# A change to a kernel

A Trainium2 kernel in raw Bass. Each change is traced through the code before it is run; then its result is given, and at the end why.

## The kernel

This version passes the check below. Parts that the changes do not touch are left out, as marked.

~~~python
import math
from contextlib import ExitStack
import numpy as np
import concourse.bass as bass
from concourse import mybir
DEBUG = None
FLAG_FROM = 0.0
F32 = mybir.dt.float32
BF16 = mybir.dt.bfloat16
F32R = mybir.dt.float32r
U32 = mybir.dt.uint32
U8 = mybir.dt.uint8
# ... lines 13 to 15 left out
P = 128
C, T, N = 16, 128, 64
L = 1024
KC = L // P
HEADS, KV, DH = 32, 8, 32
GRP = HEADS // KV
NQKV = L + 2 * KV * DH
# ... lines 23 to 29 left out
LA = L // LB
HC = 8
NCH = T // HC
def s4d_phase(nc, d, cst, s4d_out, weff_out, qbuf, wload):
    ctx = ExitStack()
    with ctx:
        sb = lambda name, shape, dt=F32: ctx.enter_context(nc.sbuf_tensor(name, shape, dt))
        sem = lambda name: ctx.enter_context(nc.semaphore(name))
# ... lines 38 to 52 left out
        TT = sb("TT", [P, 2, T])
        W1T = sb("W1T", [P, T, LA]); W2T = sb("W2T", [P, T, LA])
# ... lines 55 to 57 left out
        G = sb("G", [P, 2, HC, C, LA])
# ... lines 59 to 61 left out
        def q_at(k):
            return (NCH - 1 - k) * HC
# ... lines 64 to 68 left out
        ps = ctx.enter_context(nc.psum_tensor("ps", [P, 8, 512], F32))
        B_W = 4
        d_co = sem("d_co"); d_ba = [sem("d_ba0"), sem("d_ba1")]; d_wb = [sem("d_wb0"), sem("d_wb1")]; d_ws = [sem("d_ws0"), sem("d_ws1")]
        s_c = sem("s_c"); s_mf = sem("s_mf"); s_ws = sem("s_ws"); s_ba = sem("s_ba"); s_wfe = sem("s_wfe"); s_wm = sem("s_wm"); s_we = sem("s_we")
        s_td = sem("s_td"); s_ang1 = sem("s_ang1"); s_rnd = sem("s_rnd"); s_dr = sem("s_dr")
        d_cst = sem("d_cst"); d_par = sem("d_par"); d_x = sem("d_x"); d_st = [sem("d_st0"), sem("d_st1")]
        s_dve = sem("s_dve"); s_exp1 = sem("s_exp1"); s_rate = sem("s_rate"); s_exp2 = sem("s_exp2")
        s_ang = sem("s_ang"); s_sin = sem("s_sin"); s_xs = sem("s_xs"); s_w = sem("s_w")
        s_tr = sem("s_tr"); s_ev = sem("s_ev"); s_turn = sem("s_turn"); s_qs = sem("s_qs"); s_a1 = sem("s_a1")
        s_dec = sem("s_dec"); s_qd = sem("s_qd"); s_g1 = sem("s_g1"); s_g2 = sem("s_g2"); s_g = sem("s_g"); s_mm = sem("s_mm")
        s_st = sem("s_st")
        NB_TR = 1 + C // 4 + C // 4 + LA // 4 + LA // 4
        with nc.Block() as block:
            @block.sync
            def _(sp):
# ... lines 84 to 96 left out
                def load_block(i, half):
                    cols = bass.ds(i * P, P)
# ... lines 99 to 106 left out
                def store(i, more):
                    for par in range(2):
                        sp.wait_ge(s_st, 4 * i + 2 * par + 2)
                        dst = s4d_out[:, :, bass.ds((i * 2 + par) * HC, HC), :].rearrange("c a t b -> (c a) (t b)")
                        sp.dma_start(dst, ST[:, par, :]).then_inc(d_st[par], 16)
                        sp.wait_ge(s_we, 2 * i + par + 1)
                        sp.dma_start(weff_out[bass.ds(i, 1), :, par * 512:par * 512 + 512].rearrange("o p n -> (o p) n"), wst[:, par, :]).then_inc(d_ws[par], 16)
# ... lines 114 to 126 stand in the diff
                sp.wait_ge(d_st[1], 16 * NCH // 2)
            @block.vector
            def _(dve):
                n = [0]
                def link(ins):
# ... lines 132 to 146 left out
                link(V.tensor_scalar(u[:, :], th[:, :], ROUND, ROUND, ALU.add, ALU.subtract))
                link(V.tensor_tensor(th[:, :], th[:, :], u[:, :], ALU.subtract))
# ... lines 149 to 153 left out
                link(V.tensor_scalar(u[:, :], t128[:, :], ROUND, ROUND, ALU.add, ALU.subtract))
                link(V.tensor_tensor(t128[:, :], t128[:, :], u[:, :], ALU.subtract))
# ... lines 156 to 159 left out
                link(V.tensor_scalar(tmp[:, :, :, :], ang[:, :, :, :], ROUND, ROUND, ALU.add, ALU.subtract))
                V.tensor_tensor(ang[:, :, :, :], ang[:, :, :, :], tmp[:, :, :, :], ALU.subtract).then_inc(s_ang, 1)
# ... lines 162 to 176 left out
                for out, a, b, op in ((qr, zr, zi, ALU.add), (qi, zi, zr, ALU.subtract)):
# ... lines 178 to 181 left out
                for out, a, b, op in ((wr, qr, qi, ALU.subtract), (wi, qi, qr, ALU.add)):
# ... lines 183 to 192 left out
                link(V.tensor_tensor(W1[:, :, :, 0], tmp[:, 0, :, :], tmp[:, 1, :, :], ALU.subtract))
# ... lines 194 to 200 left out
                def turns(i):
# ... lines 202 to 207 left out
                    V.scalar_tensor_tensor(chunk, rnd[:, :], rbig[:, 0:1], chunk, ALU.subtract, ALU.subtract).then_inc(s_turn, 1)
# ... lines 209 to 213 left out
                dve.wait_ge(s_qs, NCH)
                def mix(i):
                    for par in range(2):
# ... lines 217 to 224 left out
                        V.tensor_tensor(Qd[:, par, :, :], Q[:, bass.ds(q_at(k), HC), :], Ed[:, par, :, :], ALU.mult).then_inc(s_qd, 1)
                        dve.wait_ge(s_g1, k + 1)
                        dve.wait_ge(s_g2, k + 1)
                        V.tensor_tensor(G[:, par, :, :, :], G[:, par, :, :, :], G2[:, par, :, :, :], ALU.add).then_inc(s_g, 1)
# ... lines 229 to 232 left out
            def _(pool):
                G = nc.gpsimd
                iota = iota_b[:, :].unsqueeze(1).to_broadcast([P, HC, LB])
                pool.wait_ge(s_ev, 1)
                def angles(i):
                    rate = TT[:, 0, bass.ds(i * HC, HC)].unsqueeze(2).to_broadcast([P, HC, LB])
                    G.tensor_tensor(Q[:, bass.ds(q_at(i), HC), :], iota, rate, ALU.mult).then_inc(s_a1, 1)
# ... lines 240 to 243 left out
                G.tensor_tensor(co1[:, :, :, :], co1[:, :, :, :], mf1[:, :, :, :], ALU.mult).then_inc(s_c, 1)
                pool.wait_ge(s_c, 1)
                G.tensor_tensor(ws[:, :, 0:R0], co0[:, :, 0, :], co0[:, :, 1, :], ALU.add)
                G.tensor_tensor(ws[:, :, R0:RR], co1[:, :, 0, :], co1[:, :, 1, :], ALU.add).then_inc(s_c, 1)
                pool.wait_ge(s_c, 2)
                G.tensor_tensor(ws[:, :, 0:R0], ws[:, :, 0:R0], co0[:, :, 2, :], ALU.add)
                G.tensor_tensor(ws[:, :, R0:RR], ws[:, :, R0:RR], co1[:, :, 2, :], ALU.add).then_inc(s_ws, 1)
                with pool.Fori(NCH // 2, NCH) as i:
                    angles(i)
                def exponents(i):
                    rate = TT[:, 1, bass.ds((i * 2 + 1) * HC, HC)].unsqueeze(2).to_broadcast([P, HC, LB])
                    G.tensor_tensor(Ed[:, 1, :, :], iota, rate, ALU.mult).then_inc(s_dr, 1)
                def mix(i, ahead):
# ... lines 257 to 263 left out
                    if ahead:
                        pool.wait_ge(s_qd, 2 * i + 2)
# ... lines 266 to 273 left out
            def _(pe):
# ... lines 275 to 312 left out
                def mm(i):
                    for par in range(2):
                        pe.wait_ge(s_qd, 2 * i + par + 1)
# ... lines 316 to 330 left out
            def _(act):
                A = nc.scalar.activation
                act.wait_ge(d_par, 64)
                A(dt[:, :], logdt[:, :], ACT.Exp)
                A(Ar[:, :], invA[:, :], ACT.Exp).then_inc(s_exp1, 1)
# ... lines 336 to 338 left out
                A(dec[:, :, :], dec[:, :, :], ACT.Exp).then_inc(s_exp2, 1)
# ... lines 340 to 342 left out
                A(ang[:, :, :, :], ang[:, :, :, :], ACT.Sin, scale=TWO_PI).then_inc(s_sin, 1)
                bank = [0]
                def ev(dst, nb):
                    act.wait_ge(s_tr, bank[0] + 1)
                    A(dst, ps[:, bank[0] % 8, 0:nb * P].rearrange("p (k t) -> p k t", t=P), ACT.Copy).then_inc(s_ev, 1)
# ... lines 348 to 350 left out
                A(mf0[:, :, :, :], m0[:, :, :, :], ACT.Copy)
                A(mf1[:, :, :, :], m1[:, :, :, :], ACT.Copy).then_inc(s_mf, 1)
# ... lines 353 to 358 left out
                with act.Fori(0, NCH) as i:
                    act.wait_ge(s_turn, i + 1)
                    chunk = Q[:, bass.ds(q_at(i), HC), :]
                    A(chunk, chunk, ACT.Sin, bias=qturn[:, 0:1], scale=-TWO_PI).then_inc(s_qs, 1)
                act.wait_ge(s_ba, KC)
                A(wf[:, :].rearrange("p (h n) -> p h n", h=2), ps[0:RR, B_W:B_W + 2, :], ACT.Copy, scale=0.5).then_inc(s_wfe, 1)
                def decays(i, par):
                    if par:
                        act.wait_ge(s_dr, i + 1)
                        A(Ed[:, 1, :, :], Ed[:, 1, :, :], ACT.Exp).then_inc(s_dec, 1)
                        return
                    if not (isinstance(i, int) and i == 0):
                        act.wait_ge(s_qd, 2 * i - 1)
                    for j in range(HC):
                        last = A(Ed[:, 0, j, :], iota_b[:, :], ACT.Exp, scale=TT[:, 1, bass.ds(i * 2 * HC + j, 1)])
                    last.then_inc(s_dec, 1)
                def stage(i, ahead):
                    for par in range(2):
                        if ahead:
# ... lines 378 to 380 left out
                        for q in range(HC // 4):
                            act.wait_ge(s_mm, 4 * i + 2 * par + q + 1)
                            A(ST[:, par, q * 512:(q + 1) * 512], ps[:, par * 2 + q, :], ACT.Copy).then_inc(s_st, 1)
# ... lines 384 to 386 left out
                        A(wst[:, par, :], ps[:, B_W + par, :], ACT.Copy).then_inc(s_we, 1)
# ... lines 388 to 390 left out
                with act.Fori(1, NCH // 2 - 1) as i:
                    stage(i, True)
                stage(NCH // 2 - 1, False)
# ... lines 394 to 397 left out
def attention_phase(nc, d, cst, s4d_out, HO, wraw, d_w):
    ctx = ExitStack()
    with ctx:
        sb = lambda name, shape, dt=F32: ctx.enter_context(nc.sbuf_tensor(name, shape, dt))
        sem = lambda name: ctx.enter_context(nc.semaphore(name))
        ident, nhalf, eps = cst["ident"], cst["nhalf"], cst["eps"]
        h3 = HO[:, :].rearrange("p (c l) -> p c l", l=L)
        NG = HEADS // 4
        SCALE = 1.0 / math.sqrt(DH)
        mask = sb("mask", [P, 4 * T], BF16); identb = sb("identb", [P, P], BF16)
        cosr = sb("cosr", [P, DH]); sinr = sb("sinr", [P, DH])
        whi = sb("whi", [P, KC, NQKV], F32R); wlo = sb("wlo", [P, KC, NQKV], F32R)
        xn = sb("xn", [P, L]); xhi = sb("xhi", [P, KC, T], F32R); xlo = sb("xlo", [P, KC, T], F32R)
        st = sb("st", [P, 2, 6]); mv = sb("mv", [P, 2]); ve = sb("ve", [P, 1]); rs = sb("rs", [P, 1]); nop = sb("nop1", [P, 4])
        rp1 = sb("rp1", [P, 2, 512]); rp2 = sb("rp2", [P, 2, 512]); qk = sb("qk", [P, L + KV * DH])
        qT = sb("qT", [P, 2, 4, T]); kT = sb("kT", [P, 2, 4, T])
        vnew = sb("vnew", [P, KV * DH]); Vt = sb("Vt", [P, KV * DH])
        mx = sb("mx", [P, 2, 4]); pr = sb("pr", [P, 2, 4, T]); pT = sb("pT", [P, 2, 4 * T])
        rsum = sb("rsum", [P, 2, 4])
# ... lines 417 to 422 stand in the diff
        s_tr = sem("s_tr1"); s_rev = sem("s_rev"); s_qkv = sem("s_qkv"); s_rp = sem("s_rp"); s_qk = sem("s_qk"); s_vn = sem("s_vn"); s_v = sem("s_v")
# ... lines 424 to 430 stand in the diff
        with nc.Block() as block:
            @block.sync
            def _(sp):
                for t, name in ((mask, "mask"), (identb, "identb"), (cosr, "cosr"), (sinr, "sinr")):
                    sp.dma_start(t[:, :], d[name]).then_inc(d_c, 16)
                def load(c):
                    sp.dma_start(h3[:, bass.ds(c, 1), :].rearrange("p o (a b) -> p (o a) b", b=LB),
                                 s4d_out[bass.ds(c, 1), :, :, :].rearrange("o a t b -> t (o a) b")).then_inc(d_h, 16)
                load(0)
                with sp.Fori(1, FREE) as c:
                    sp.wait_ge(d_h, c * 16)
                    load(c)
                for j in range(2):
                    sp.wait_ge(s_wlo[j], 3)
                with sp.Fori(FREE, C) as c:
# ... lines 446 to 460 stand in the diff
                    pool.wait_ge(s_rs, i * 2 + 1)
                    G.tensor_tensor(rs[:, :], ve[:, :], nhalf[:, :], ALU.pow).then_inc(s_rs, 1)
                def rope(i, m):
                    pool.wait_ge(s_rp, i * 3 + m + 1)
                    if m == 0:
                        wait(pool, s_tr, i, 3, 0)
                    w = slice(0, KVD) if m == 0 else slice(KVD + (m - 1) * 512, KVD + m * 512)
                    out = qk[:, w]
                    a, b = (x[:, m % 2, 0:512 if m else KVD] for x in (rp1, rp2))
                    if m:
                        out = out.rearrange("p (gi jj e) -> p jj gi e", gi=4, e=DH)
                        a, b = (x.rearrange("p (jj gi e) -> p jj gi e", gi=4, e=DH) for x in (a, b))
                    G.tensor_tensor(out, a, b, ALU.add).then_inc(s_qk, 1)
                def body(i, ahead):
                    rope(i, 0)
                    if ahead:
                        norm(i + 1)
# ... lines 478 to 484 stand in the diff
                body(C - 1, False)
            @block.vector
            def _(dve):
                V = nc.vector
                dve.wait_ge(d_c, 64)
                def stats(i):
                    dve.wait_ge(d_h, (i + 1) * 16)
                    V.bn_stats(st[:, 0, :], h3[:, bass.ds(i, 1), 0:512])
                    V.bn_stats(st[:, 1, :], h3[:, bass.ds(i, 1), 512:1024]).then_inc(s_ln, 1)
# ... lines 494 to 496 left out
                def normalise(i):
                    dve.wait_ge(s_rs, i * 2 + 2)
                    wait(dve, s_tx, i, 2, 0)
                    V.tensor_scalar(xn[:, :], h3[:, bass.ds(i, 1), :], mv[:, 0:1], rs[:, 0:1], ALU.subtract, ALU.mult).then_inc(s_xn, 1)
                def rope(i, m):
                    dve.wait_ge(s_qkv, i * 3 + m + 1)
                    wait(dve, s_qk, i, 3, m - 1)
                    w = 512 if m else KVD
                    src = ps[:, B_Q + m % 2, 0:w].rearrange("p (h e) -> p h e", e=DH)
                    hd = w // DH
                    a, b = (x[:, m % 2, 0:w].rearrange("p (h e) -> p h e", e=DH) for x in (rp1, rp2))
                    if m == 0:
                        V.tensor_copy(vnew[:, :], ps[:, B_Q, w:2 * w]).then_inc(s_vn, 1)
                    V.tensor_tensor(a, src,
                                    cosr[:, :].unsqueeze(1).to_broadcast([P, hd, DH]), ALU.mult)
                    for half in range(2):
                        other = slice((1 - half) * 16, (1 - half) * 16 + 16)
                        own = slice(half * 16, half * 16 + 16)
                        last = V.tensor_tensor(b[:, :, own], src[:, :, other],
                                               sinr[:, own].unsqueeze(1).to_broadcast([P, hd, 16]), ALU.mult)
                    last.then_inc(s_rp, 1)
                def low_x(i):
                    wait(dve, s_qkv, i, 3, 0)
                    for half in range(2):
                        dve.wait_ge(s_txe, i * 2 + half + 1)
                        w = slice(4 * half, 4 * half + 4)
                        V.tensor_tensor(xlo[:, w, :].rearrange("p k t -> p (k t)"), ps[:, B_R + half, :],
                                        xhi[:, w, :].rearrange("p k t -> p (k t)").bitcast(F32), ALU.subtract).then_inc(s_xlo, 1)
                def values(i):
# ... lines 526 to 531 stand in the diff
                    dve.wait_ge(s_mx, i * NG + g + 1)
                    V.tensor_scalar(mx[:, g % 2, :], mx[:, g % 2, :], -SCALE, None, ALU.mult).then_inc(s_nmx, 1)
                def probabilities(i, g):
                    dve.wait_ge(s_exp, i * NG + g + 1)
                    V.reciprocal(rsum[:, g % 2, :], rsum[:, g % 2, :]).then_inc(s_rc, 1)
                    dve.wait_ge(s_rc, i * NG + g + 1)
                    for j in range(4):
                        last = V.tensor_scalar(pr[:, g % 2, j, :], pr[:, g % 2, j, :], rsum[:, g % 2, j:j + 1], None, ALU.mult)
                    last.then_inc(s_pn, 1)
                def body(i, first, second, ahead):
                    for s in range(NG + 2):
                        if second and 1 <= s <= NG:
# ... lines 544 to 551 stand in the diff
                            stats(i + 1)
                        if ahead and s == 5:
# ... lines 554 to 567 stand in the diff
                    body(i, True, True, True)
                body(C - 1, True, True, False)
                body(C, False, True, False)
# ... lines 571 to 594 stand in the diff
                    last.then_inc(s_tr, 1)
                def project(i, steps, split):
                    for step in steps:
                        m, k = divmod(step, KC)
                        if k == 0:
                            if m == 0:
                                wait(pe, s_rp, i, 3, 0)
                                pe.wait_ge(s_xlo, i * 2 + 2)
                            if m == 1:
# ... lines 604 to 611 stand in the diff
                        last = M(out, xlo[:, k, :], whi[:, k, n], start=False, stop=(k == KC - 1))
                        if k == KC - 1:
                            last.then_inc(s_qkv, 1)
# ... lines 615 to 620 stand in the diff
                    M(out, qT[:, g // 4, g % 4, :], kT[:, g // 4, :, :].rearrange("p j t -> p (j t)"), start=False, stop=True).then_inc(s_sc, 1)
                def probsT(i, g):
                    pe.wait_ge(s_pn, i * NG + g + 1)
                    wait(pe, s_pte, i, NG, g)
                    for j in range(4):
                        last = nc.tensor.transpose(ps[:, B_PT, j * T:(j + 1) * T], pr[:, g % 2, j, :], ident[:, :])
# ... lines 627 to 636 stand in the diff
                        if second and s >= 2:
                            probsT(i - 1, s - 2)
                        if second and s < NG and s > 0:
                            scores(i - 1, s)
                        if first:
# ... lines 642 to 659 stand in the diff
                    body(i, True, True, True)
                body(C - 1, True, True, False)
                body(C, False, True, False)
            @block.scalar
            def _(act):
                A = nc.scalar.activation
                def evict_x(i):
                    wait(act, s_qkv, i, 3, 0)
# ... lines 668 to 679 stand in the diff
                        wait(act, s_sc, i, NG, 0)
                        for jj in range(4):
                            rows = slice(32 * jj, 32 * jj + 32)
                            A(kT[rows, :, jj, :], ps[rows, B_R, 0:2 * T].rearrange("p (j t) -> p j t", t=T), ACT.Copy).then_inc(s_rev, 1)
                    else:
                        A(qT[:, m - 1, :, :].rearrange("p g t -> p (g t)"), ps[:, B_R + m % 2, :], ACT.Copy).then_inc(s_rev, 1)
                def exps(i, g):
                    act.wait_ge(s_nmx, i * NG + g + 1)
                    wait(act, s_pt, i, NG, g - 1)
                    for j in range(4):
                        last = A(pr[:, g % 2, j, :], ps[:, B_S + g % 2, j * T:(j + 1) * T], ACT.Exp, bias=mx[:, g % 2, j:j + 1], scale=SCALE,
                                 accum_out=rsum[:, g % 2, j:j + 1])
                    last.then_inc(s_exp, 1)
                def evict_pT(i, g):
                    act.wait_ge(s_pt, i * NG + g + 1)
                    wait(act, s_pv, i, NG, g - 1)
                    A(pT[:, g % 2, :], ps[:, B_PT, :], ACT.Copy).then_inc(s_pte, 1)
                def outputs(i, g):
                    act.wait_ge(s_pv, i * NG + g + 1)
                    for jj in range(4):
                        rows = slice(32 * jj, 32 * jj + 32)
                        last = A(h3[rows, bass.ds(i, 1), g * T:(g + 1) * T], ps[rows, B_PV, jj * T:(jj + 1) * T], ACT.Copy)
                    last.then_inc(s_pve, 1)
                def body(i, first, second, ahead):
                    for s in range(NG + 2):
                        if second and s >= 2:
                            evict_pT(i - 1, s - 2)
                        if first and s == NG + 1:
# ... lines 708 to 726 stand in the diff
                    body(i, True, True, True)
                body(C - 1, True, True, False)
                body(C, False, True, False)
def lora_phase(nc, d, cst, s4d_out, HO, adapt, up):
    ctx = ExitStack()
    with ctx:
        sb = lambda name, shape, dt=F32: ctx.enter_context(nc.sbuf_tensor(name, shape, dt))
        sem = lambda name: ctx.enter_context(nc.semaphore(name))
        ident, eps, nhalf = cst["ident"], cst["eps"], cst["nhalf"]
        h3 = HO[:, :].rearrange("p (c l) -> p c l", l=L)
# ... lines 737 to 740 left out
        wo = sb("wo", [P, KC, L]); whi = sb("wohi", [P, KC, L], F32R); wlo = sb("wolo", [P, KC, L], F32R)
        ohi = sb("ohi", [P, L], F32R); olo = sb("olo", [P, L], F32R)
        xn = sb("xn2", [P, L]); xT = sb("xT2", [P, KC, T])
        st = sb("st2", [P, 2, 6]); mv = sb("mv2", [P, 2]); ve = sb("ve3", [P, 1]); rs = sb("rs2", [P, 1]); nop = sb("nop2", [P, 4])
        ra = sb("ra", [P, EA]); top = sb("top", [P, 8]); at = sb("at", [P, 8], U32); atf = sb("atf", [P, 1])
        rw = sb("rw", [P, E]); wh = sb("wh", [P, E, R]); whT = sb("whT", [P, T])
        ps = ctx.enter_context(nc.psum_tensor("ps2", [P, 8, 512], F32))
        B_O, B_TN, B_UP, B_RA, B_WH = 2, 4, 4, 6, 7
        d_c = sem("d_c2"); d_wo = [sem("d_wo0"), sem("d_wo1")]; d_h = sem("d_h2")
        s_str = sem("s_str"); s_sev = sem("s_sev"); s_whi = sem("s_wohi"); s_wlo = [sem("s_wolo0"), sem("s_wolo1")]; s_ohi = sem("s_ohi")
        s_oc = sem("s_oc"); s_to = sem("s_to"); s_toe = sem("s_toe"); s_tn = sem("s_tn"); s_tne = sem("s_tne"); s_wo = sem("s_wo"); s_res = sem("s_res"); s_ln = sem("s_ln2"); s_mv = sem("s_mv2")
        s_rs = sem("s_rs2"); s_xn = sem("s_xn2"); s_ra = sem("s_ra"); s_rae = sem("s_rae"); s_top = sem("s_top"); s_wh = sem("s_wh")
        s_wht = sem("s_wht"); s_whe = sem("s_whe"); s_up = sem("s_up"); s_out = sem("s_out2")
        def wait(eng, s, i, per, extra):
            if late_enough(i, per, extra):
                eng.wait_ge(s, count(i, per, extra))
        with nc.Block() as block:
            @block.sync
            def _(sp):
# ... lines 760 to 764 left out
                src = d["L0_attn_Wo"].rearrange("(jh jj gi e) n -> jj e jh gi n", jh=2, jj=4, gi=4)
                for jh in range(2):
                    for jj in range(4):
                        sp.dma_start(wo[32 * jj:32 * jj + 32, 4 * jh:4 * jh + 4, :], src[jj, :, jh, :, :]).then_inc(d_wo[jh], 16)
                def load(c):
                    sp.dma_start(h0[:, :].rearrange("p (a b) -> p a b", b=LB),
                                 s4d_out[bass.ds(c, 1), :, :, :].rearrange("o a t b -> t (o a) b")).then_inc(d_h, 16)
                load(0)
                with sp.Fori(1, C) as c:
# ... lines 774 to 776 left out
            def low_parts(eng, ops, j):
                for jh in range(2):
                    k = slice(4 * jh + 2 * j, 4 * jh + 2 * j + 2)
                    eng.wait_ge(s_whi, jh + 1)
                    ops.tensor_tensor(wlo[:, k, :], wo[:, k, :], whi[:, k, :].bitcast(F32), ALU.subtract).then_inc(s_wlo[j], 1)
            @block.gpsimd
            def _(pool):
                def own(i):
                    wait(pool, s_wo, i, 2, 0)
                    pool.wait_ge(s_ohi, i + 1)
                    nc.gpsimd.tensor_tensor(olo[:, :], h3[:, bass.ds(i, 1), :], ohi[:, :].bitcast(F32), ALU.subtract).then_inc(s_oc, 1)
                own(0)
                low_parts(pool, nc.gpsimd, 1)
                def body(i, ahead):
                    if ahead:
# ... lines 792 to 800 left out
            def _(dve):
# ... lines 802 to 804 left out
                def residual(i, half):
# ... lines 806 to 811 left out
                    V.tensor_tensor(h3[:, bass.ds(i, 1), w], ps[:, B_O + half, :], h0[:, w], ALU.add).then_inc(s_res, 1)
# ... lines 813 to 821 left out
                def normalise(i):
                    dve.wait_ge(s_rs, i * 2 + 2)
                    wait(dve, s_tn, i, 2, 0)
                    V.tensor_scalar(xn[:, :], h3[:, bass.ds(i, 1), :], mv[:, 0:1], rs[:, 0:1], ALU.subtract, ALU.mult).then_inc(s_xn, 1)
                def choose(i):
# ... lines 827 to 831 left out
                    V.max_index(at[:, :], top[:, :], ra[:, 0:E]).then_inc(s_top, 1)
                    dve.wait_ge(s_top, i * 4 + 2)
                    V.tensor_copy(atf[:, :], at[:, 0:1]).then_inc(s_top, 1)
# ... lines 835 to 861 left out
            def _(pe):
                M = nc.tensor.matmul
# ... lines 864 to 875 left out
                def output(i, half, split):
# ... lines 877 to 879 left out
                    for k in range(KC):
                        if split and half == 0 and k % 2 == 0:
                            pe.wait_ge(s_wlo[k // 2 % 2], k // 4 + 1)
# ... lines 883 to 887 left out
                def body(i, first, second):
# ... lines 889 to 902 left out
                    if second:
# ... lines 904 to 907 left out
                        for half in range(2):
                            M(ps[:, B_UP + half, :], whT[:, :], up[:, half * 512:half * 512 + 512], start=True, stop=True).then_inc(s_up, 1)
# ... lines 910 to 915 left out
            def _(act):
                A = nc.scalar.activation
                def own(i):
                    wait(act, s_wo, i, 2, 0)
                    A(ohi[:, :], h3[:, bass.ds(i, 1), :], ACT.Copy).then_inc(s_ohi, 1)
                own(0)
                for k in range(KC):
                    act.wait_ge(s_str, k + 1)
                    A(adapt[:, k, :], ps[:, k, 0:EA], ACT.Copy).then_inc(s_sev, 1)
                for k in range(KC):
                    act.wait_ge(s_str, KC + k + 1)
                    A(up[:, k * P:(k + 1) * P], ps[:, k, 0:P], ACT.Copy).then_inc(s_sev, 1)
                for jh in range(2):
                    act.wait_ge(d_wo[jh], 64)
                    k = slice(4 * jh, 4 * jh + 4)
                    A(whi[:, k, :], wo[:, k, :], ACT.Copy).then_inc(s_whi, 1)
                own(1)
                def body(i, first, second, ahead):
                    if second:
                        wait(act, s_ra, i, 1, -1)
                        for half in range(2):
                            act.wait_ge(s_tn, (i - 1) * 2 + half + 1)
                            A(xT[:, 4 * half:4 * half + 4, :].rearrange("p k t -> p (k t)"), ps[:, B_TN + half, :], ACT.Copy).then_inc(s_tne, 1)
                        act.wait_ge(s_ra, i)
                        wait(act, s_wh, i, 1, -1)
                        A(ra[:, :], ps[:, B_RA, 0:EA], ACT.Copy).then_inc(s_rae, 1)
                        act.wait_ge(s_wht, i)
                        wait(act, s_up, i, 2, -2)
                        A(whT[:, :], ps[:, B_WH, 0:P], ACT.Copy).then_inc(s_whe, 1)
# ... lines 945 to 956 left out
def correlation_phase(nc, d, cst, HO, vals, idxs, means, rstds, prefetch):
    ctx = ExitStack()
    with ctx:
        sb = lambda name, shape, dt=F32: ctx.enter_context(nc.sbuf_tensor(name, shape, dt))
        sem = lambda name: ctx.enter_context(nc.semaphore(name))
        ident, eps, nhalf = cst["ident"], cst["eps"], cst["nhalf"]
        h3 = HO[:, :].rearrange("p (c l) -> p c l", l=L)
# ... lines 964 to 972 left out
        ps = ctx.enter_context(nc.psum_tensor("ps4", [P, 8, 512], F32))
        B_T, B_F, B_E, B_O = 0, 2, 6, 7
        d_c = sem("d_c4")
        s_ln = sem("s_ln4"); s_mv = sem("s_mv4"); s_rs = sem("s_rs4"); s_y = sem("s_y4"); s_keep = sem("s_keep"); s_ev = sem("s_ev4")
        s_fe = sem("s_fe"); s_od = sem("s_od"); s_fo = sem("s_fo"); s_t = sem("s_t4"); s_te = sem("s_te4"); s_f = sem("s_f4"); s_sq = sem("s_sq")
        s_pw = sem("s_pw"); s_inv = sem("s_inv"); s_even = sem("s_even"); s_corr = sem("s_corr"); s_mid = sem("s_mid"); s_max = sem("s_max"); s_idx = sem("s_idx")
        s_kv = sem("s_kv")
        def wait(eng, s, i, per, extra):
            if late_enough(i, per, extra):
                eng.wait_ge(s, count(i, per, extra))
        back = lambda t, hi, n: t[:, hi:hi - n:-1]
        with nc.Block() as block:
            @block.sync
            def _(sp):
                for t, name in ((fwd, "fwd"), (signs, "signs"), (nyq, "nyq"), (invE, "invE"), (invX, "invX"), (invO, "invO")):
                    sp.dma_start(t[tuple([slice(None)] * len(t.shape))], d[name]).then_inc(d_c, 16)
                prefetch(sp)
            @block.gpsimd
            def _(pool):
                G = nc.gpsimd
                def norm(t):
                    pool.wait_ge(s_mv, t + 1)
                    G.tensor_tensor(ve[:, :], mv[:, 1:2], eps[:, :], ALU.add).then_inc(s_rs, 1)
                    pool.wait_ge(s_rs, t * 2 + 1)
                    G.tensor_tensor(rs[:, :], ve[:, :], nhalf[:, :], ALU.pow).then_inc(s_rs, 1)
                    pool.wait_ge(s_rs, t * 2 + 2)
                    G.tensor_copy(rstds[:, bass.ds(t, 1)], rs[:, :])
                    G.tensor_copy(means[:, bass.ds(t, 1)], mv[:, 0:1]).then_inc(s_keep, 1)
                def odd(t, k):
                    pool.wait_ge(s_y, t + 1)
                    wait(pool, s_fo, t, 3, 0)
                    G.tensor_tensor(od[:, 1:K1], y[:, 1:K1], back(y, L - 1, K1 - 1), ALU.subtract).then_inc(s_od, 1)
                    pool.wait_ge(s_od, t + 1)
                    wait(pool, s_t, t, 2, -2)
                    G.tensor_tensor(fold[:, k % 2, 1, 1:K2], od[:, 1:K2], back(od, K1 - 1, K2 - 1), ALU.subtract).then_inc(s_fo, 1)
                    G.tensor_tensor(fold[:, k % 2, 3, 0:K2 - 1], od[:, 1:K2], back(od, K1 - 1, K2 - 1), ALU.add).then_inc(s_fo, 1)
                    G.tensor_copy(fold[:, k % 2, 3, K2 - 1:K2], od[:, K2:K2 + 1]).then_inc(s_fo, 1)
                def powers(g):
                    for j in range(4):
# ... lines 1012 to 1014 left out
                        G.tensor_tensor(power[:, j, :], sqr[:, j % 2, :], sqi[:, j, :], ALU.add).then_inc(s_pw, 1)
# ... lines 1016 to 1086 left out
            def _(pe):
                M = nc.tensor.matmul
# ... lines 1089 to 1114 left out
                def inverse(t, k):
                    rows = slice(k * T, (k + 1) * T)
# ... lines 1117 to 1141 left out
            def _(act):
                A = nc.scalar.activation
# ... lines 1144 to 1173 left out
def shift_phase(nc, d, cst, HO, vals, idxs, means, rstds, scale, shift, weff, d_weff, whi, wlo):
    ctx = ExitStack()
    with ctx:
        sb = lambda name, shape, dt=F32: ctx.enter_context(nc.sbuf_tensor(name, shape, dt))
        sem = lambda name: ctx.enter_context(nc.semaphore(name))
        ident = cst["ident"]
        h3 = HO[:, :].rearrange("p (c l) -> p c l", l=L)
# ... lines 1181 to 1186 left out
        ps = ctx.enter_context(nc.psum_tensor("ps5", [P, 512], F32))
        s = sem("s_chain5"); s_d = sem("s_diff"); s_e = sem("s_exp5"); s_f = sem("s_flag"); s_ft = sem("s_flagT"); s_r = sem("s_roll"); s_hi = sem("s_hi5")
        with nc.Block() as block:
# ... lines 1190 to 1206 left out
            def _(dve):
# ... lines 1208 to 1215 left out
                V.tensor_tensor(ex[:, :, :], v, v[:, :, 0:1].to_broadcast([P, C, NV]), ALU.subtract).then_inc(s_d, 1)
# ... lines 1217 to 1252 left out
                with dve.If(general > 0):
# ... lines 1254 to 1269 left out
                    with dve.Fori(0, C) as t:
                        tile = h3[:, bass.ds(t, 1), :]
                        at = t * per_tile + base
                        after(at)
                        V.tensor_scalar(y[:, :], tile, means[:, bass.ds(t, 1)], rstds[:, bass.ds(t, 1)], ALU.subtract, ALU.mult).then_inc(s_r, 1)
                        with dve.Fori(0, 2 * NV) as q:
# ... lines 1276 to 1288 left out
                            V.scalar_tensor_tensor(tile, ra[:, :], wv[:, bass.ds(t, 1), bass.ds(q, 1)], tile, ALU.mult, ALU.add).then_inc(s_r, 1)
                    V.memset(scale[:, :], 1.0)
                    V.memset(shift[:, :], 0.0)
def output_phase(nc, d, cst, HO, scale, shift, work, whi, wlo, out):
    ctx = ExitStack()
    with ctx:
        sb = lambda name, shape, dt=F32: ctx.enter_context(nc.sbuf_tensor(name, shape, dt))
        sem = lambda name: ctx.enter_context(nc.semaphore(name))
        ident, eps, nhalf = cst["ident"], cst["eps"], cst["nhalf"]
        h2 = HO[:, :].rearrange("p (c l) -> p c l", l=L)
        h3, hb, o = (work[:, 2 * j:2 * j + 2, :] for j in range(3))
# ... lines 1300 to 1302 left out
        ps = ctx.enter_context(nc.psum_tensor("ps7", [P, 8, 512], F32))
        d_b = sem("d_b7"); d_out = [sem("d_out0"), sem("d_out1")]
        s_h = sem("s_h7"); s_ln = sem("s_ln7"); s_mv = sem("s_mv7"); s_rs = sem("s_rs7"); s_xn = sem("s_xn7"); s_hb = sem("s_hb7")
        s_t = sem("s_t7"); s_te = sem("s_te7"); s_lo = sem("s_lo7"); s_mm = sem("s_mm7"); s_o = sem("s_o7")
        def wait(eng, s, i, per, extra):
            if late_enough(i, per, extra):
                eng.wait_ge(s, count(i, per, extra))
# ... lines 1310 to 1315 left out
        with nc.Block() as block:
            @block.sync
            def _(sp):
                sp.dma_start(bias[:, :], d["L1_ffn_b_base"].rearrange("(a n) -> a n", a=1).to_broadcast([P, L])).then_inc(d_b, 16)
                def store(i):
                    for p in range(2):
                        sp.wait_ge(s_o, i * 4 + 2 * p + 2)
                        sp.dma_start(out[bass.ds(i * 2 + p, 1), :, :].rearrange("o t l -> t (o l)"), o[:, p, :]).then_inc(d_out[p], 16)
# ... lines 1324 to 1328 left out
            def _(pool):
                G = nc.gpsimd
                pool.wait_ge(d_b, 16)
                def body(i):
                    for p in range(2):
                        pool.wait_ge(s_mv, i * 2 + p + 1)
                        G.tensor_tensor(ve[:, :], mv[:, 1:2], eps[:, :], ALU.add).then_inc(s_rs, 1)
                        pool.wait_ge(s_rs, i * 4 + 2 * p + 1)
                        G.tensor_tensor(rs[:, :], ve[:, :], nhalf[:, :], ALU.pow).then_inc(s_rs, 1)
                        wait(pool, s_o, i, 4, 2 * p - 2)
                        G.tensor_tensor(hb[:, p, :], h3[:, p, :], bias[:, :], ALU.add).then_inc(s_hb, 1)
                pairs(pool, body, NP - 1)
            @block.vector
            def _(dve):
                V = nc.vector
                def norm(i, p):
# ... lines 1345 to 1357 left out
                    V.tensor_scalar(xn[:, :], h3[:, p, :], mv[:, 0:1], rs[:, 0:1], ALU.subtract, ALU.mult).then_inc(s_xn, 1)
                def low_x(i, p):
                    wait(dve, s_mm, i, 4, 2 * p - 2)
                    for half in range(2):
                        dve.wait_ge(s_te, i * 4 + 2 * p + half + 1)
                        k = slice(4 * half, 4 * half + 4)
                        V.tensor_tensor(xlo[:, p, k, :].rearrange("p k t -> p (k t)"), ps[:, 2 * p + half, :],
                                        xhi[:, p, k, :].rearrange("p k t -> p (k t)").bitcast(F32), ALU.subtract).then_inc(s_lo, 1)
# ... lines 1366 to 1395 left out
            def _(pe):
                M = nc.tensor.matmul
# ... lines 1398 to 1427 left out
            def _(act):
                def body(i):
                    for p in range(2):
                        wait(act, s_mm, i, 4, 2 * p - 2)
                        for half in range(2):
                            act.wait_ge(s_t, i * 4 + 2 * p + half + 1)
                            nc.scalar.activation(xhi[:, p, 4 * half:4 * half + 4, :].rearrange("p k t -> p (k t)"), ps[:, 2 * p + half, :], ACT.Copy).then_inc(s_te, 1)
                pairs(act, body, NP - 1)
def constants():
# ... lines 1437 to 1443 left out
    pos = np.arange(T, dtype=np.float32)
# ... lines 1445 to 1455 left out
    c["mask"] = np.tile(np.where(np.tril(np.ones((T, T), bool)), 0.0, -1e30).astype(np.float32), (1, GRP)).astype(bf16)
# ... lines 1457 to 1485 left out
def build(nc, d, out, s4d_out, weff_out):
    ctx = ExitStack()
    with ctx:
        sb = lambda name, shape, dt=F32: ctx.enter_context(nc.sbuf_tensor(name, shape, dt))
        cst = {"ident": sb("ident", [P, P]), "iota_b": sb("iota_b", [P, LB]), "quarter": sb("quarter", [P, 1]), "avec": sb("avec", [P, LA]),
               "eps": sb("eps", [P, 1]), "qturn": sb("qturn", [P, 1]), "rbig": sb("rbig", [P, 1]), "nhalf": sb("nhalf", [P, 1])}
# ... lines 1492 to 1502 stand in the diff
        with ExitStack() as wctx:
            adapt = wctx.enter_context(nc.sbuf_tensor("adapt", [P, KC, E + E * R], F32))
            up = wctx.enter_context(nc.sbuf_tensor("up", [P, L], F32))
            lora_phase(nc, d, cst, s4d_out, H, adapt, up)
        vals, idxs = sb("vals", [P, C, 8]), sb("idxs", [P, C, 8])
# ... lines 1508 to 1513 left out
        whi, wlo = sb("weffhi", [P, KC, L], F32R), sb("wefflo", [P, KC, L], F32R)
        shift_phase(nc, d, cst, H, vals, idxs, means, rstds, scale, shift, work, d_weff, whi, wlo)
        output_phase(nc, d, cst, H, scale, shift, work, whi, wlo, out)
        if DEBUG in ("B1", "B2"):
            with nc.semaphore("dbg") as dbg, nc.Block() as block:
# ... lines 1519 to 1523 left out
def kernel(**inputs):
# ... lines 1525 to 1533 left out
    kind = "ExternalOutput" if DEBUG == "A" else "Internal"
    s4d_out = nc.dram_tensor("s4d_out", [C, LA, T, LB], F32, kind=kind).ap()
    out = nc.dram_tensor("out", [C, T, L], F32, kind="ExternalOutput").ap()
# ... lines 1537 to 1540 left out
~~~

## The check

Each version is built for the chip and then run in the instruction-level simulator with its race detector on. The run must end, and the outputs must be finite and agree with the reference within bounds. A version can fail by a data race, a semaphore race, a deadlock, NaN or inf, wrong values, a read of memory that it has not written, or a refusal by the build. The simulator fills memory that was never written with NaN and refuses most reads of bytes that still belong to an earlier tile.

## Change 1, to the kernel above

~~~diff
--- before.py
+++ after.py
@@ -114,13 +114,11 @@
                         if more:
                             sp.wait_ge(s_wm, 2 * i + par + 1)
                             load_block(i + 1, par)
-                part = NCH // 2 * 3 // 4
-                with sp.Fori(0, part) as i:
+                    sp.wait_ge(s_qd, 2 * i + 2)
+                    wload(sp, i)
+                with sp.Fori(0, NCH // 2 - 1) as i:
                     store(i, True)
-                sp.wait_ge(s_qd, 2 * part)
-                wload(sp)
-                for i in range(part, NCH // 2):
-                    store(i, i + 1 < NCH // 2)
+                store(NCH // 2 - 1, False)
                 for half in range(2):
                     sp.wait_ge(d_ws[half], 16 * KC)
                 sp.wait_ge(d_st[0], 16 * NCH // 2)
@@ -417,6 +415,7 @@
         ps = ctx.enter_context(nc.psum_tensor("ps1", [P, 8, 512], F32))
         B_R, B_Q, B_S, B_PT, B_PV = 0, 2, 4, 6, 7
         KVD = KV * DH
+        SPLIT = (slice(0, 5), slice(5, KC))
         FREE = C - KC * NQKV // L
         d_c = sem("d_c"); d_h = sem("d_h")
         s_ln = sem("s_ln"); s_mv = sem("s_mv"); s_rs = sem("s_rs"); s_xn = sem("s_xn"); s_zero = sem("s_zero")
@@ -424,7 +423,7 @@
         s_tx = sem("s_tx"); s_txe = sem("s_txe"); s_xlo = sem("s_xlo")
         s_whi = sem("s_whi"); s_wlo = [sem("s_wlo0"), sem("s_wlo1")]
         s_sc = sem("s_sc"); s_mx = sem("s_mx"); s_nmx = sem("s_nmx"); s_exp = sem("s_exp"); s_rc = sem("s_rc"); s_pn = sem("s_pn"); s_pt = sem("s_pt")
-        s_pte = sem("s_pte"); s_pv = sem("s_pv"); s_pve = sem("s_pve")
+        s_pte = sem("s_pte"); s_pv = sem("s_pv"); s_pve = sem("s_pve"); s_pvd = sem("s_pvd")
         def wait(eng, s, i, per, extra):
             if late_enough(i, per, extra):
                 eng.wait_ge(s, count(i, per, extra))
@@ -446,15 +445,13 @@
                     sp.wait_ge(d_h, c * 16)
                     load(c)
                 sp.wait_ge(d_h, C * 16)
-            def low_parts(eng, ops, j):
-                for m in range(3):
-                    k, n = slice(4 * j, 4 * j + 4), slice(m * 512, m * 512 + 512)
-                    eng.wait_ge(s_whi, 2 * m + j + 1)
-                    ops.tensor_tensor(wlo[:, k, n], wraw[:, k, n], whi[:, k, n].bitcast(F32), ALU.subtract).then_inc(s_wlo[j], 1)
+            def low_part(eng, ops, j, m):
+                k, n = SPLIT[j], slice(m * 512, m * 512 + 512)
+                eng.wait_ge(s_whi, 2 * m + j + 1)
+                ops.tensor_tensor(wlo[:, k, n], wraw[:, k, n], whi[:, k, n].bitcast(F32), ALU.subtract).then_inc(s_wlo[j], 1)
             @block.gpsimd
             def _(pool):
                 G = nc.gpsimd
-                G.memset(kT[:, :, :, :], 0.0).then_inc(s_zero, 1)
                 def norm(i):
                     pool.wait_ge(s_mv, i + 1)
                     G.tensor_tensor(ve[:, :], mv[:, 1:2], eps[:, :], ALU.add).then_inc(s_rs, 1)
@@ -478,7 +475,9 @@
                     rope(i, 1)
                     rope(i, 2)
                 norm(0)
-                low_parts(pool, G, 1)
+                for m in range(3):
+                    low_part(pool, G, 1, m)
+                G.memset(kT[:, :, :, :], 0.0).then_inc(s_zero, 1)
                 body(0, True)
                 with pool.Fori(1, C - 1) as i:
                     body(i, True)
@@ -526,6 +525,12 @@
                     dve.wait_ge(s_vn, i + 1)
                     wait(dve, s_pv, i, NG, 0)
                     V.tensor_copy(Vt[:, :], vnew[:, :]).then_inc(s_v, 1)
+                def last_outputs(i):
+                    dve.wait_ge(s_pv, i * NG + NG)
+                    for jj in range(4):
+                        rows = slice(32 * jj, 32 * jj + 32)
+                        last = V.tensor_copy(h3[rows, bass.ds(i, 1), (NG - 1) * T:NG * T], ps[rows, B_S, jj * T:(jj + 1) * T])
+                    last.then_inc(s_pvd, 1)
                 def maxima(i, g):
                     dve.wait_ge(s_sc, i * NG + g + 1)
                     V.tensor_reduce(mx[:, g % 2, :], ps[:, B_S + g % 2, :].rearrange("p (h k) -> p h k", k=T), AX.X, ALU.max).then_inc(s_mx, 1)
@@ -544,8 +549,6 @@
                             probabilities(i - 1, s - 1)
                         if second and s < NG:
                             maxima(i - 1, s)
-                        if first and s == NG + 1:
-                            rope(i, 2)
                         if first and s == 2:
                             rope(i, 0)
                         if ahead and s == 4:
@@ -554,14 +557,20 @@
                             normalise(i + 1)
                         if first and s == 6:
                             rope(i, 1)
+                    if first:
+                        rope(i, 2)
                     if ahead:
                         low_x(i + 1)
+                    if second:
+                        last_outputs(i - 1)
                     if first:
                         values(i)
                 stats(0)
                 normalise(0)
-                low_parts(dve, V, 0)
+                low_part(dve, V, 0, 0)
                 low_x(0)
+                low_part(dve, V, 0, 1)
+                low_part(dve, V, 0, 2)
                 body(0, True, False, True)
                 body(1, True, True, True)
                 with dve.Fori(2, C - 1) as i:
@@ -571,24 +580,21 @@
             @block.tensor
             def _(pe):
                 M = nc.tensor.matmul
-                def transpose_x(i, peeled):
+                def transpose_x(i):
                     pe.wait_ge(s_xn, i + 1)
                     for half in range(2):
-                        if not peeled:
-                            pe.wait_ge(s_rev, i * 6 - 2 + half)
+                        wait(pe, s_rev, i, 6, -6 - half)
                         for k in range(4):
                             last = nc.tensor.transpose(ps[:, B_R + half, k * P:(k + 1) * P], xn[:, (4 * half + k) * P:(4 * half + k + 1) * P], ident[:, :])
                         last.then_inc(s_tx, 1)
                 def transpose_qk(i, m, ahead):
                     pe.wait_ge(s_qk, i * 3 + m + 1)
-                    if m == 0:
-                        wait(pe, s_rev, i, 6, 0)
-                    elif m == 1:
-                        pe.wait_ge(s_xlo, i * 2 + 2)
+                    if m == 2:
+                        pe.wait_ge(s_rev, i * 6 + 4)
                     elif ahead:
-                        pe.wait_ge(s_xlo, i * 2 + 3)
+                        pe.wait_ge(s_xlo, i * 2 + 3 + m)
                     else:
-                        pe.wait_ge(s_rev, i * 6 + 4)
+                        pe.wait_ge(s_rev, i * 6 - m)
                     blocks = range(2) if m == 0 else range(4 * m - 2, 4 * m + 2)
                     for q, blk in enumerate(blocks):
                         last = nc.tensor.transpose(ps[:, B_R + m % 2, q * P:(q + 1) * P], qk[:, blk * P:(blk + 1) * P], ident[:, :])
@@ -604,8 +610,8 @@
                                 wait(pe, s_rp, i, 3, -1)
                             if m == 2:
                                 pe.wait_ge(s_rp, i * 3 + 1)
-                        if split and k % 4 == 0:
-                            pe.wait_ge(s_wlo[k // 4], m + 1)
+                        if split and k in (0, 5):
+                            pe.wait_ge(s_wlo[k // 5], m + 1)
                         out, n = ps[:, B_Q + m % 2, :], slice(m * 512, m * 512 + 512)
                         M(out, xhi[:, k, :], whi[:, k, n], start=(k == 0), stop=False)
                         M(out, xhi[:, k, :], wlo[:, k, n], start=False, stop=False)
@@ -615,6 +621,7 @@
                 def scores(i, g):
                     if g == 0:
                         pe.wait_ge(s_rev, i * 6 + 6)
+                        wait(pe, s_pvd, i, 1, 0)
                     wait(pe, s_exp, i, NG, g - 1)
                     out = ps[:, B_S + g % 2, :]
                     M(out, identb[:, :], mask[:, :], start=True, stop=False)
@@ -627,10 +634,11 @@
                     last.then_inc(s_pt, 1)
                 def values(i, g):
                     pe.wait_ge(s_pte, i * NG + g + 1)
-                    wait(pe, s_pve, i, NG, g)
                     if g == 0:
                         pe.wait_ge(s_v, i + 1)
-                    M(ps[:, B_PV, :], Vt[:, (g // 4) * P:(g // 4 + 1) * P], pT[:, g % 2, :], start=True, stop=True).then_inc(s_pv, 1)
+                    if g < NG - 1:
+                        wait(pe, s_pve, i, NG - 1, g)
+                    M(ps[:, B_PV if g < NG - 1 else B_S, :], Vt[:, (g // 4) * P:(g // 4 + 1) * P], pT[:, g % 2, :], start=True, stop=True).then_inc(s_pv, 1)
                 STEPS = [0, 4, 8, 10, 12, 14, 16, 18, 20, 24, 24]
                 def body(i, first, second, ahead):
                     for s in range(NG + 2):
@@ -642,18 +650,15 @@
                             project(i, range(STEPS[s], STEPS[s + 1]), not second)
                         if second and s == 0:
                             scores(i - 1, 0)
-                        if first and s == NG + 1:
-                            transpose_qk(i, 1, ahead)
                         if second and s >= 2:
                             values(i - 1, s - 2)
-                        if first and s == NG:
-                            transpose_qk(i, 0, ahead)
-                    if ahead:
-                        transpose_x(i + 1, False)
+                        if ahead and s == NG - 1:
+                            transpose_x(i + 1)
                     if first:
-                        transpose_qk(i, 2, ahead)
+                        for m in range(3):
+                            transpose_qk(i, m, ahead)
                 pe.wait_ge(d_c, 64)
-                transpose_x(0, True)
+                transpose_x(0)
                 body(0, True, False, True)
                 body(1, True, True, True)
                 with pe.Fori(2, C - 1) as i:
@@ -668,12 +673,10 @@
                     for half in range(2):
                         act.wait_ge(s_tx, i * 2 + half + 1)
                         A(xhi[:, 4 * half:4 * half + 4, :].rearrange("p k t -> p (k t)"), ps[:, B_R + half, :], ACT.Copy).then_inc(s_txe, 1)
-                def high_parts():
-                    act.wait_ge(d_w, 48)
-                    for m in range(3):
-                        for j in range(2):
-                            k, n = slice(4 * j, 4 * j + 4), slice(m * 512, m * 512 + 512)
-                            A(whi[:, k, n], wraw[:, k, n], ACT.Copy).then_inc(s_whi, 1)
+                def high_part(m):
+                    for k in SPLIT:
+                        n = slice(m * 512, m * 512 + 512)
+                        A(whi[:, k, n], wraw[:, k, n], ACT.Copy).then_inc(s_whi, 1)
                 def evict_qk(i, m):
                     act.wait_ge(s_tr, i * 3 + m + 1)
                     if m == 0:
@@ -708,19 +711,20 @@
                             evict_qk(i, 0)
                         if second and s >= 3:
                             outputs(i - 1, s - 3)
+                        if ahead and s == NG:
+                            evict_x(i + 1)
                         if second and s < NG:
                             exps(i - 1, s)
                         if first and s == NG + 1:
                             evict_qk(i, 1)
-                    if second:
-                        outputs(i - 1, NG - 1)
-                    if ahead:
-                        evict_x(i + 1)
                     if first:
                         evict_qk(i, 2)
+                act.wait_ge(d_w, 48 * KC)
+                high_part(0)
+                evict_x(0)
+                high_part(1)
+                high_part(2)
                 act.wait_ge(s_zero, 1)
-                high_parts()
-                evict_x(0)
                 body(0, True, False, True)
                 body(1, True, True, True)
                 with act.Fori(2, C - 1) as i:
@@ -1492,11 +1496,11 @@
         H = sb("H", [P, C * L])
         with nc.semaphore("d_w") as d_w:
             wraw = H[:, C * L - KC * NQKV:].rearrange("p (k n) -> p k n", n=NQKV)
-            def wload(sp):
+            def wload(sp, i):
                 at = 0
                 for name in ("L0_attn_Wk", "L0_attn_Wv", "L0_attn_Wq"):
                     w = d[name].shape[1]
-                    sp.dma_start(wraw[:, :, at:at + w], d[name].rearrange("(k p) n -> p k n", p=P)).then_inc(d_w, 16)
+                    sp.dma_start(wraw[:, bass.ds(KC - 1 - i, 1), at:at + w].rearrange("p o n -> p (o n)"), d[name][bass.ds((KC - 1 - i) * P, P), :]).then_inc(d_w, 16)
                     at += w
             s4d_phase(nc, d, cst, s4d_out, weff_out, H, wload)
             attention_phase(nc, d, cst, s4d_out, H, wraw, d_w)
~~~

### Trace

1. Hunks in order.
- s4d sync: `wload(sp, i)` moves into `store`, after `s_qd >= 2i+2`; the loop runs 0..6, then `store(7, False)`.
- `SPLIT` is k 0:5 and 5:8; new semaphore `s_pvd`.
- `low_part(j, m)` uses SPLIT; the `kT` memset moves behind Pool's low parts.
- DVE: new `last_outputs` reads bank B_S=4 and writes `h3`; `rope(i,2)` moves after the loop; `low_x(0)` sits between low parts.
- PE: new `s_rev`/`s_xlo` waits in `transpose_x` and `transpose_qk` (banks 0, 1); `s_wlo` at k 0 and 5; `scores` waits `s_pvd`; `values(i,7)` writes bank 4; `s_pve` counts 7 per tile; `transpose_x(i+1)` moves to s=7; all `transpose_qk` come after the loop.
- ACT: `high_part(m)`; `evict_x(i+1)` moves to s=8; `outputs(.,7)` is removed; `d_w >= 48*KC`.
- `wload`: one k block per call, k = 7-i.

2. Weight load. NCH=16, KC=8, NG=8, FREE=16-12=4. Eight calls of three DMAs give 8*48=384=48*KC, the full count. `wraw` starts at element 16384-12288=4096; block k covers 4096+1536k onward. H is passed as `qbuf`; the definition of Q is left out. If Q is [P,128,128], chunk k sits at element (15-k)*1024, which agrees with the old code (12 chunks done frees 4096 onward). Call i=0: chunks 0,1 free 14336 onward, block 7 starts at 14848. Call i=3: free from 8192, block 4 starts at 10240. Call i=7: all free. The `s_qd` wait covers the DVE read of each chunk.

3. Split. `s_whi` increments run (m0,j0),(m0,j1),...; `2m+j+1` matches. PE at k=0 waits `s_wlo[0] >= m+1` for k 0..4, at k=5 `s_wlo[1]` for 5..7. Each `s_wlo[j]` ends at 3, as sync expects. ACT waits `s_zero` before `body(0)`, ahead of its first `kT` write. `low_x(0)` needs `s_txe`, given by `evict_x(0)` after `high_part(0)`, which needs only `d_w`.

4. `s_rev` rises 6 per tile: +4 for m=0 (bank 0), +1 for m=1 (bank 1), +1 for m=2 (bank 0). `transpose_x(1)` has count 0 and -1, nothing pending; `late_enough` is left out. `transpose_x(2)`: half 0 waits 6, half 1 waits 5, both tile 0's evictions of those banks. `transpose_qk(i,0)` waits `s_xlo >= 2i+3`, the DVE read of bank 0 for tile i+1, which itself followed `s_txe`; m=1 waits 2i+4; m=2 waits `s_rev >= 6i+4`. Tile 15: waits 90 and 89, tile 14's evictions. Banks 0 and 1 are ordered.

5. Does the early `evict_x(i+1)` overwrite `xhi` under `project(i)`? `wait(act, s_qkv, i, 3, 0)` with i+1 needs 3i+3, the last projection at PE s=8. Is there a cycle? ACT at s=8 blocks there. PE s=8 runs `probsT(i-1,6)` (needs `exps(6)` at ACT s=6, `s_pte` from ACT s=7), then project steps 20..23, up to there with no waits on ACT s=8. `values(i-1,6)` follows the projection. DVE: `low_x(i+1)` waits `s_txe`, reachable. PE s=9: `probsT(7)` needs `evict_pT(6)` at ACT s=8, before `evict_x`; `values(7)` needs `evict_pT(7)`, first in ACT s=9. ACT then waits `s_tr` for `evict_qk(i,0)`; PE reaches `transpose_qk(i,0)` after `values(7)`, with `s_xlo` from `low_x(i+1)`, which DVE runs after `rope(i,2)`. `rope(i,2)` needs `s_qkv >= 3i+3` and `s_qk >= 3i+1`, both available. No cycle here.

6. `s_pve`: ACT runs `outputs` for g=0..6, 7 per tile. `values(i,g)` waits 7i+g: for g=0 the last output of tile i-1, otherwise output g-1. `values(i-1,6)` needs `outputs(5)` at ACT s=8, placed before `evict_x`. Bank 7 is covered.

7. Bank 4 write by `values(i,7)`. Last readers: `maxima(i,6)` and `exps(i,6)`. PE earlier waited `s_pn` for g=6, which follows `s_exp` and the maxima chain. `last_outputs` waits `s_pv >= 8i+8`; `scores(i+1,0)` waits `s_pvd >= i+1`. In PE body(i+2), s=0 projects first, then scores; DVE gave `s_pvd` in the previous body. The write to `h3` tile i columns 896:1024 follows `normalise(i)` through the `s_xn`, PE, `s_pv` chain. Operands are fp32 PSUM to SBUF, starting at 0/32/64/96, which DVE accepts. The four copies write disjoint partitions.

8. `qT` and `kT`. `evict_qk(i,0)` waits `s_sc >= 8i`; the later evictions follow `s_tr`, issued on PE after all `scores(i-1)`. Does Pool overwrite `qk` under a transpose? `wait(pool, s_tr, i, 3, 0)` needs 3i, all three transposes of tile i-1. Pool `norm(i+1)` follows `rope(i,0)`, fed at DVE s=2, before `normalise` at s=5 and PE s=7.

9. Removed wait in `transpose_qk` m=1 (`s_xlo >= 2i+2`): covered by 2i+4, or for tile 15 by project's own `s_xlo` wait. `xn` is protected by `s_tx`. `xlo` by `wait(dve, s_qkv, ...)` in `low_x`.

10. B_Q banks 2/3. m=0 of tile i waits `s_rp >= 3i`, which is `rope(i-1,2)`, now after DVE's loop but ahead of `low_x(i)`. Unchanged in effect. `vnew` copied at `rope(i,0)`, read by `values(i)` after `s_vn`, and the next write follows on DVE a body later, as before; `Vt` waits `s_pv >= 8i`.

11. DVE neighbours of `last_outputs`. Before it is `low_x`, after it `values`, then `probabilities`/`maxima` of the next body; none shares bytes with its `h3` output. `stats(i+1)` reads other tiles. `low_part(dve,0,1)` and `low_x(0)` touch different tensors. Pool's memset of `kT` touches nothing the low parts use.

12. Sync loads of tiles 4..15 overwrite `wraw` after `s_wlo[j] >= 3`; each low part follows its `s_whi`, and `s_wlo[1] >= 3` implies `s_whi >= 6`, so ACT's reads are done.

13. Semaphore ambiguity. `d_w` has a single wait at the full 384. Consecutive `wload` DMAs write disjoint bytes. `s_pvd` has one incrementer. The `s_rev` waits fall on values reached by one ACT instruction each. One remaining doubt: the register loop now uses `(KC - 1 - i) * P` with a `Fori` index on the DRAM side and `KC - 1 - i` on the SBUF side; `q_at(i)` has the same form for engine operands, and `load(c)` uses a dynamic SBUF offset in a DMA, both forms the printed code already builds; how the builder treats these is not shown.

14. Weighing. No fault is found in the printed lines. The riskiest new accesses are the PE write of bank 4 in `values(i,7)`, closed by the `s_pn` chain before it and `wait(pe, s_pvd, i, 1, 0)` after it, and the weight DMA over Q, closed by `sp.wait_ge(s_qd, 2 * i + 2)` under the layout in step 2. The version is expected to pass.

Verdict before the run: it passes the check (chance of passing: 77 in 100).

### Result

The version passed the check.

## Why change 1 passed

A near version failed with a data race:

~~~text
PsumBankConflict: PSUM bank conflict (core 0): Activation READ(ps1) and the earlier PE WRITE(ps1) both use PSUM bank 0, partitions 0-31, and nothing orders them: the earlier instruction is PE instruction #368 and engine Activation is only synchronized with PE instructions through #366.
Prior Instruction I-1861 :  PE Matmult out=[dt.float32@ps1_set+128:[[4096, 128], [1, 128]]] in=[dt.float32@ident_set:[[128, 128], [1, 128]], dt.float32@qk_set+128:[[1280, 128], [1, 128]]] start_tensor_calc=True stop_tensor_calc=True is_transpose=True tile_size=(128, 128) tile_position=(0, 0)  update:S[s_tr1]++1
[cut]
~~~

From that version to this one:

~~~diff
--- before.py
+++ after.py
@@ -593,5 +593,5 @@
                         pe.wait_ge(s_rev, i * 6 + 4)
                     elif ahead:
-                        pe.wait_ge(s_xlo, i * 2 + 4)
+                        pe.wait_ge(s_xlo, i * 2 + 3 + m)
                     else:
                         pe.wait_ge(s_rev, i * 6 - m)
@@ -651,8 +651,4 @@
                         if second and s == 0:
                             scores(i - 1, 0)
-                        if first and s == NG + 1:
-                            transpose_qk(i, 1, ahead)
-                        if second and s >= 2:
-                            values(i - 1, s - 2)
                         if second and s >= 2:
                             values(i - 1, s - 2)
~~~

The fragile place is `s_tr`. ACT's `evict_qk` waits `act.wait_ge(s_tr, i * 3 + m + 1)`, which names the right bank only if PE increments exactly three times per tile, in order m=0,1,2. `for m in range(3): transpose_qk(i, m, ahead)`, the only remaining call, keeps that. The counting rule comes from the code. The Trainium skill, PSUM — Partial Sum Buffer, adds that two engines on one bank × quadrant must be ordered by a semaphore; the message agrees.

The near version kept an extra `transpose_qk(i, 1, ahead)` at `s == NG + 1`. It writes bank 1 and increments `s_tr` first, so `evict_qk(i, 0)` is released before the m=0 transposes into bank 0. The message fits. I-1861 writes `ps1_set+128` from `qk_set+128` and updates `s_tr1`, so it is the second m=0 transpose (#368). ACT is synchronized through #366, two instructions earlier, likely the last extra transpose. The reader of partitions 0-31 is likely the first `kT` copy, likely in tile 0.

The old order also ran m=1 at that step, but there m=0 came earlier, at `s == NG`. The doubled `values` call would double `s_pv`; no run shows its effect. Hardware: not run.

The trace in hindsight. Steps 4 to 7 decided it, and their counts recompute: `s_rev` 6 and 5, then 90 and 89; `s_pve` 7 per tile; `s_pvd` i+1. Step 2's `d_w` 384 recomputes too.

One gap: step 4 closed banks 0 and 1 only for PE writes after earlier reads. It did not count `s_tr` against ACT's wait `i * 3 + m + 1`, which is where the near version broke; steps 5 and 8 only touched it.

Step 2 rested on a guessed shape of Q, and step 4 on the left-out `late_enough`. Step 13 leaned on existing forms for the register offsets. The result settles these three for the build and the simulator only.

To carry over. When PE transposes are moved within a loop and one counting semaphore releases their PSUM evictions, list every remaining call site. Check that the n-th increment still comes from the instruction that writes the bank the n-th wait reads.
